# A change to a kernel

A Trainium2 kernel in Tile. Each change is traced through the code before it is run; then its result is given, and at the end why.

## The inputs

From the reference program:

~~~python
kernel_name = 'mk_decoder_preln_d2_seqx_r4_5f9f77'
~~~

The reference program's inputs, by name, type and shape:

~~~text
x: float32 [8, 112, 512]
ctx_2048: float32 [8, 375, 512]
mask_BxS2_ik0: int32 [8, 375]
mask_BxS2_bk0: bool [8, 375]
L0_attn_wq: float32 [512, 512]
L0_attn_bq: float32 [512]
L0_attn_wk: float32 [512, 512]
L0_attn_bk: float32 [512]
L0_attn_wv: float32 [512, 512]
L0_attn_bv: float32 [512]
L0_attn_wo: float32 [512, 512]
L0_attn_bo: float32 [512]
L0_xattn_Wq: float32 [512, 512]
L0_xattn_bq: float32 [512]
L0_xattn_Wk: float32 [512, 512]
L0_xattn_bk: float32 [512]
L0_xattn_Wv: float32 [512, 512]
L0_xattn_bv: float32 [512]
L0_xattn_Wo: float32 [512, 512]
L0_xattn_bo: float32 [512]
L0_xattn_ln_gamma: float32 [512]
L0_xattn_ln_beta: float32 [512]
L0_xattn_residual_scale: float32 []
L0_ffn_ln1_w: float32 [512]
L0_ffn_ln2_w: float32 [512]
L0_ffn_Wq: float32 [512, 4096]
L0_ffn_Wk: float32 [512, 512]
L0_ffn_Wv: float32 [512, 512]
L0_ffn_Wo: float32 [4096, 512]
L0_ffn_Wr: float32 [512, 32]
L0_ffn_expert_bias: float32 [32]
L0_ffn_Wg: float32 [32, 512, 256]
L0_ffn_Wu: float32 [32, 512, 256]
L0_ffn_Wd: float32 [32, 256, 512]
L0_ffn_Wsg: float32 [512, 256]
L0_ffn_Wsu: float32 [512, 256]
L0_ffn_Wsd: float32 [256, 512]
L1_attn_Wq: float32 [512, 512]
L1_attn_Wk: float32 [512, 512]
L1_attn_Wv: float32 [512, 512]
L1_attn_Wo: float32 [512, 512]
L1_attn_learnable_bias: float32 [32, 256]
L1_attn_softmax_offset: float32 [32]
L1_xattn_norm_w: float32 [512]
L1_xattn_wq: float32 [512, 512]
L1_xattn_wk: float32 [512, 512]
L1_xattn_wv: float32 [512, 512]
L1_xattn_wo: float32 [512, 512]
L1_xattn_wg: float32 [512, 512]
L1_ffn_w_gate: float32 [2048, 512]
L1_ffn_w_up: float32 [2048, 512]
L1_ffn_w_down: float32 [512, 2048]
~~~

## The kernel

This version passes the check below. Parts that the changes do not touch are left out, as marked.

~~~python
from contextlib import ExitStack, contextmanager
from functools import partial
from itertools import chain
import numpy as np
import concourse.bass as bass
import concourse.tile as tile
from concourse import mybir
from concourse._compat import with_exitstack
from concourse.masks import make_causal_mask, make_identity
FP = mybir.dt.float32
BF = mybir.dt.bfloat16
U8 = mybir.dt.uint8
# ... lines 13 to 15 left out
AX = mybir.AxisListType
PSUM = bass.MemoryType.PSUM
P = 128
B, S, D = 8, 112, 512
S2 = 375
NT = B * S
NTT = NT // P
HALF = NT // 2
HB = B // 2
KC = D // P
NKC = 3
KEYS = S2 // NKC
TAIL = 96
EARLY = S2 - TAIL
NEXP, NI, TOPK = 32, 256, 8
# ... lines 31 to 33 left out
NROWS = 4
SLOTS_MIN = 66
SLOTS = -(-NBLK // NWB) * NWB
NEG = -1.0e30
STRUCK = -3.0e38
LAG = 5
@with_exitstack
def decoder(ctx: ExitStack, tc: tile.TileContext, a, out: bass.AP):
# ... lines 42 to 58 left out
    V, A, G, T = (Engine(e) for e in (nc.vector, nc.scalar, nc.gpsimd, nc.tensor))
# ... lines 60 to 64 left out
    const = ctx.enter_context(tc.tile_pool(name="const", bufs=1))
    xp = ctx.enter_context(tc.tile_pool(name="xp", bufs=1))
    wp = ctx.enter_context(tc.tile_pool(name="wp", bufs=6))
    act = ctx.enter_context(tc.tile_pool(name="act", bufs=1))
    sm = ctx.enter_context(tc.tile_pool(name="sm", bufs=3))
    rowp = ctx.enter_context(tc.tile_pool(name="rowp", bufs=3))
    work = [None]
    ps = ctx.enter_context(tc.tile_pool(name="ps", bufs=2, space=PSUM))
    @contextmanager
    def phase(name, waits="pool"):
        with tc.tile_pool(name=name, bufs=1, reuse_waits=waits) as stay, tc.tile_pool(
# ... lines 76 to 79 left out
    bank = [ps.tile([P, 512], FP, tag=f"bank{i}", name=f"bank{i}", bufs=1) for i in range(8)]
# ... lines 81 to 86 left out
    def sc_ps():
        return bank[2 + turn("sc")]
    def tp_ps():
        return bank[4 + turn("tp")]
    def o_ps():
        return bank[6:]
# ... lines 93 to 117 left out
    bq0, bk0, bq1, bk1, ln1w, ln2w, normw = (cols[:, 4 * i : 4 * i + 4] for i in range(7))
# ... lines 119 to 124 left out
    ident = const.tile([P, P], FP, tag="ident", name="ident")
# ... lines 126 to 132 left out
    causal4 = causal.unsqueeze(1).to_broadcast([S, 4, S])
    def rsqrt(dst, src, *terms):
        for i, (gain, add) in enumerate(terms):
# ... lines 136 to 143 left out
        for i, (gain, add) in enumerate(terms):
# ... lines 145 to 147 left out
        for _ in range(3):
# ... lines 149 to 153 left out
    def row_scales(src, root=rsqrt, terms=(ONCE,)):
# ... lines 155 to 160 left out
    def normed(dst, src, mvr, scale=None):
        V.tensor_scalar(dst, src, mvr[:, 0:1], mvr[:, 2:3] if scale is None else scale,
                        ALU.subtract, ALU.mult)
    def transpose_tile(hT, src, t, weight=None):
        tp = tp_ps()
        for c in range(KC):
            T.transpose(tp[:, c * P : (c + 1) * P], src[:, c * P : (c + 1) * P], ident)
        dst = hT[:, :, t * P : (t + 1) * P]
        tpv = tp.rearrange("p (c q) -> p c q", c=KC)
        if weight is None:
            A.copy(dst, tpv)
        else:
            V.tensor_tensor(dst, tpv, weight.unsqueeze(2).to_broadcast([P, KC, P]), ALU.mult)
    def normed_rows(bufs=3):
        return rowp.tile([P, D], FP, tag="xn", name="xn", bufs=bufs)
    def layernorm_T(hT, root=rsqrt):
# ... lines 177 to 182 left out
        return act.tile([P, KC, NT], FP, tag="hT", name="hT")
    def matmul_k(dst, lhs, rhs, n=KC):
        for k in range(n):
            T.matmul(dst, lhs(k), rhs(k), start=(k == 0), stop=(k == n - 1))
    def project_T(hT, w, c, half):
        pp = mm_ps()
        matmul_k(
            pp[:, :HALF],
            lambda k: w[:, k, c * P : (c + 1) * P],
            lambda k: hT[:, k, half * HALF : (half + 1) * HALF],
        )
        return pp[:, :HALF]
    def project_T_all(dst, hT, w, bias=None):
        for half in range(2):
# ... lines 197 to 210 left out
    def value_tile(rows, nh, dh, tag, chunks=1):
# ... lines 212 to 214 left out
    def softmax_exp(s, mx):
        V.tensor_tensor(s, s, mx.unsqueeze(2).to_broadcast(list(s.shape)), ALU.subtract)
        A.activation(s, s, AF.Exp)
    def transpose_probs(s, tag):
        tp = tp_ps()
        for j in range(4):
            T.transpose(tp[:S, j * S : (j + 1) * S], s[:, j, :], ident[:S, :S])
        pT = work[0].tile([S, 4, S], FP, tag=tag, name=tag, bufs=3)
        A.copy(pT, tp[:S, : 4 * S].rearrange("p (j q) -> p j q", j=4))
        return pT
# ... lines 225 to 246 left out
    def project_rows(hT, w, t, n=KC):
        pp = mm_ps()
        matmul_k(pp, lambda k: hT[:, k, t * P : (t + 1) * P], lambda k: w[:, k, :], n)
        return pp
    def self_values(hT, w, b, va, nh, dh, bias=None):
        pp = mm_ps()
        matmul_k(pp[:S, :], lambda k: hT[:, k, b * S : (b + 1) * S], lambda k: w[:, k, :])
        src = pp[:S, :].rearrange("p (h e) -> p h e", e=dh)
# ... lines 255 to 262 left out
        for j, sc in enumerate(scores):
# ... lines 264 to 267 left out
            mx = sm.tile([S, 4], FP, tag="mx", name="mx")
# ... lines 269 to 281 left out
        pT = work[0].tile([n, KC, S], FP, tag="pTt", name="pTt", bufs=6)
# ... lines 283 to 293 left out
    def all_of(pieces):
        while True:
            try:
                next(pieces)
            except StopIteration as end:
                return end.value
    def l0_self_attention():
        wq, wk_, wv, wo = (load_w(a[n], n) for n in ("a0_wq", "a0_wk", "a0_wv", "a0_wo"))
        with phase("a0") as p0:
# ... lines 303 to 308 left out
            qT = p0.tile([P, KC, NT], FP, tag="qT", name="qT")
            kT = p0.tile([P, KC, NT], FP, tag="kT", name="kT")
            oT = p0.tile([P, KC, NT], FP, tag="oT", name="oT")
# ... lines 312 to 318 left out
            def project_out():
                for t in range(NTT):
                    while finished[0] * S < (t + 1) * P:
                        yield
                    V.tensor_tensor(x[t], x[t], project_rows(oT, wo, t), ALU.add)
                    yield
# ... lines 325 to 336 left out
            waiting = None
            for b in range(B):
# ... lines 339 to 343 left out
                if waiting is not None:
                    averages_of(oT, *waiting)
                    finished[0] = b
                next(beside)
                waiting = b, va, probs
            averages_of(oT, *waiting)
# ... lines 350 to 355 left out
        kT = work[0].tile([P, KC, S2], FP, tag="kTx", name="kTx", bufs=1)
# ... lines 357 to 388 left out
    def any_early():
        with tc.tile_pool(name="early", bufs=1) as tmp:
# ... lines 391 to 401 left out
        rows = tmp.tile([KEYS, 1], FP, tag="emr", name="emr")
        V.tensor_reduce(rows, mf.rearrange("p b k -> p (b k)"), AX.X, ALU.add)
        one = tmp.tile([KEYS, 1], FP, tag="emo", name="emo")
        G.memset(one, 1.0)
        pp = sc_ps()
# ... lines 407 to 409 left out
        m1 = tmp.tile([1, B, S2], U8, tag="em1", name="em1")
# ... lines 411 to 424 left out
        for half in range(2):
# ... lines 426 to 437 left out
    def l0_cross_attention(early, y):
        wq, wk_, wv, wo = (load_w(a[n], n) for n in ("c0_wq", "c0_wk", "c0_wv", "c0_wo"))
        with phase("c0") as p0:
            qT = p0.tile([P, KC, NT], FP, tag="qT", name="qT")
# ... lines 442 to 471 left out
            oT = p0.tile([P, KC, NT], FP, tag="oT", name="oT")
            project_T_all(qT, hT, wq, bq1)
            hT = new_hT()
            def project_out(t, bank, root):
                pp = bank()
                matmul_k(pp, lambda k: oT[:, k, t * P : (t + 1) * P], lambda k: wo[:, k, :])
                d = work[0].tile([P, D], FP, tag="d", name="d")
                V.scalar_tensor_tensor(d, pp, rs, bo, ALU.mult, ALU.add)
                mvr = row_scales(d, root)
                yield
                V.scalar_tensor_tensor(d, d, mvr[:, 0:1], gamma, ALU.subtract, ALU.mult)
                V.scalar_tensor_tensor(x[t], d, mvr[:, 2:3], x[t], ALU.mult, ALU.add)
                return (yield from block_norm(y, t, root))
# ... lines 485 to 489 left out
            LATE = 4
# ... lines 491 to 496 left out
                den = sm.tile([S, 16], FP, tag="den", name="den")
# ... lines 498 to 504 left out
            def from_last_keys(stay):
# ... lines 506 to 512 left out
                far = stay.tile([TAIL + 1, 4 * S], FP, tag="far", name="far")
# ... lines 514 to 535 left out
                def average(b, va):
                    for j in range(4):
                        pT = pTs[4 * (b % 2) + j]
                        for c in range(KC):
                            h = 4 * c + j
                            T.matmul(po[h // 8][:S, h % 8 * 33 : h % 8 * 33 + 33], pT[:, c, :],
                                     va[:, h, :], start=True, stop=True)
                    return b, outputs(po)
                waiting = turning = None
# ... lines 545 to 548 left out
                with in_order():
                    for b in range(B):
# ... lines 551 to 564 left out
                        if waiting is not None:
                            turning = average(*waiting)
                        go_on(b - 3)
                        waiting = b, va
                    turn_outputs(oT, *turning, tp_ps())
                    turning = average(*waiting)
# ... lines 571 to 573 left out
            def from_all_keys():
                mbias, mscale = mask_terms(a["c0_mask"], KEYS, B * NKC, "ma")
                for b in range(B):
                    kT, cT = context_keys(b, wk_, bk1)
                    qbd = queries_by_head(b)
                    va = context_values(cT, wv, bv)
                    po = o_ps()
                    pending = None
                    for c in range(KC):
                        pT = work[0].tile([KEYS, NKC, 4, S], FP, tag="pTx", name="pTx", bufs=1)
                        for kc in range(NKC):
                            i = b * NKC + kc
                            sc = sc_ps()
# ... lines 587 to 592 left out
                            A.activation(e, e, AF.Exp, bias=mbias[:, i : i + 1],
                                         scale=mscale[:, i : i + 1])
# ... lines 595 to 603 left out
            late = [(all_of(project_out(t, mm_ps, rsqrt)), t) for t in range(LATE, NTT)]
        return hT, late
    def by_early(early, name, last_keys, all_keys):
        n = nc.values_load(early[0:1, 0:1], min_val=0, max_val=B * S2)
        outer = work[0]
        with tc.If(n < 1) as no_early:
            with tc.tile_pool(name=f"{name}s", bufs=1) as stay, tc.tile_pool(name=f"{name}t", bufs=2) as w:
                work[0] = w
                last_keys(stay)
        with no_early.Else():
            with tc.tile_pool(name=f"{name}a", bufs=2) as w:
                work[0] = w
                all_keys()
        work[0] = outer
    far_keys = tc.dram_tile([P, KC, B, TAIL], FP, name="far_keys")
    far_values = tc.dram_tile([TAIL, B, D], FP, name="far_values")
    def last_contexts(pool, half):
        cT = pool.tile([P, HB, KC, TAIL], FP, tag=f"cTk{half}", name=f"cTk{half}")
        for i in range(HB):
            nc.sync.dma_start(cT[:, i], a["ctxT"][half * HB + i][:, :, EARLY:])
        return cT
    def last_keys(contexts, wk_):
        for half, cT in enumerate(contexts):
            bs = slice(half * HB, (half + 1) * HB)
            for c in range(KC):
                pp = mm_ps()
                matmul_k(pp[:, : HB * TAIL], lambda k: wk_[:, k, c * P : (c + 1) * P],
                         lambda k: cT[:, :, k, :])
                kT = normed_rows()
                A.copy(kT[:, : HB * TAIL], pp[:, : HB * TAIL])
                nc.sync.dma_start(far_keys[:, c, bs, :].rearrange("p b k -> p (b k)"),
                                  kT[:, : HB * TAIL])
    def last_values(b, cT, wv):
        pp = tp_ps()
        matmul_k(pp[:TAIL, :], lambda k: cT[:, k, :], lambda k: wv[:, k, :])
        yield
        va = normed_rows()
# ... lines 641 to 646 stand in the diff
        xn = normed_rows()
        normed(xn, x[t], mvr, mvr[:, 3:4])
        shift = sm.tile([P, 1], FP, tag="shift", name="shift", bufs=8)
        V.tensor_scalar(shift, mvr[:, 0:1], mvr[:, 2:3], -1.0, ALU.mult, ALU.mult)
        A.activation(y[t], x[t], AF.Identity, bias=shift, scale=mvr[:, 2:3])
        return xn
    def l0_block(yp, y, hT, late):
        weights = tc.dram_tile([NEXP * P, 3 * KC * NI], FP, name="weights")
        accs = [tc.dram_tile([NT + P, D], FP, name=f"acc{i}") for i in range(2)]
        constants = []
        l0_block_attention(y, hT, late, weights,
                           lambda: constants.extend(expert_constants(yp, accs)))
        l0_block_experts(yp, y, weights, accs, constants)
    def rope_halves(dst, pp):
        src = pp.rearrange("p (b q) -> p b q", q=S)
        d = dst.rearrange("p (b q) -> p b q", q=S)
        V.tensor_tensor(d, src, cos0.unsqueeze(1).to_broadcast([P, HB, S]), ALU.mult)
        qs = work[0].tile([P, HB, S], FP, tag="qs", name="qs")
        for lo, hi in ((0, 64), (64, 0)):
            V.tensor_tensor(
                qs[lo : lo + 64], src[hi : hi + 64],
                sin0[lo : lo + 64].unsqueeze(1).to_broadcast([64, HB, S]), ALU.mult,
            )
# ... lines 670 to 677 stand in the diff
            def project_queries(qT, wq, i):
# ... lines 679 to 740 stand in the diff
                if hg < 7:
# ... lines 742 to 763 stand in the diff
            c = sm.tile([P, 2], FP, tag="rms", name="rms", bufs=8)
            A.activation(sq, src[t], AF.Square, scale=D**-0.5, accum_out=c[:, 0:1])
            rsqrt(c[:, 1:2], c[:, 0:1], ONCE)
            xn = normed_rows()
            V.tensor_scalar_mul(xn, src[t], c[:, 1:2])
            nc.sync.dma_start(rows[t * P : (t + 1) * P, :D], xn)
            transpose_tile(hT, xn, t, weight)
    def expert_constants(pool, accs):
# ... lines 772 to 775 left out
        wgus = wp.tile([P, 2, KC, NI], FP, tag="w", name="wgus")
        wds = wp.tile([P, 2, D], FP, tag="w", name="wds")
# ... lines 778 to 780 left out
        zero = normed_rows()
# ... lines 782 to 785 left out
    def l0_block_experts(yp, y, weights, accs, constants):
        with phase("e0") as p0:
            wbuf = [p0.tile([P, 3, KC * NI], FP, tag=f"wb{i}", name=f"wb{i}") for i in range(NWB - 2)]
            sort = ExitStack()
            sp = sort.enter_context(tc.tile_pool(name="sort", bufs=1))
# ... lines 791 to 807 left out
            part = counted("part", P, 1, 0, 1, 1)
# ... lines 809 to 811 left out
            before = sp.tile([P, P], BF, tag="before", name="before")
            G.affine_select(out=before, in_=ones, compare_op=ALU.is_gt, fill=0.0, base=0,
                            pattern=[[1, P]], channel_multiplier=-1)
            upto = sp.tile([NEXP, NEXP], BF, tag="upto", name="upto")
            G.affine_select(out=upto, in_=ones[:NEXP, :NEXP], compare_op=ALU.is_ge, fill=0.0,
                            base=0, pattern=[[1, NEXP]], channel_multiplier=-1)
# ... lines 818 to 832 left out
            wbuf.append(yp.tile([P, 3, KC * NI], FP, tag="y", name="wby"))
# ... lines 834 to 862 left out
            def fill(n):
                for _ in range(n):
                    next(shared, None)
            def product():
                dst, pg, pu = products.pop(0)
                sg = sp.tile([P, HALF], FP, tag="sg", name="sg", bufs=2)
                A.activation(sg, pg, AF.Silu)
                V.tensor_tensor(dst, sg, pu, ALU.mult)
# ... lines 871 to 877 left out
                    top = sm.tile([P, 8], FP, tag="top", name="top")
# ... lines 879 to 896 left out
                more = sm.tile([NEXP, NTT], FP, tag="more", name="more")
# ... lines 898 to 908 left out
                total = p0.tile([P, 1], I32, tag="total", name="total")
# ... lines 910 to 915 left out
                block = sp.tile([P, SLOTS], FP, tag="block", name="block")
# ... lines 917 to 919 left out
                first = sp.tile([P, NEXP], FP, tag="first", name="first")
# ... lines 921 to 1004 left out
                tok = sp.tile([P, SLOTS], FP, tag="tok", name="tok")
# ... lines 1006 to 1015 left out
                wbuf.append(act.tile([P, 3, KC * NI], FP, tag="hT", name="wbh"))
# ... lines 1017 to 1023 left out
            def turned(i):
                h = rows[i % NROWS]
                tp = tp_ps()
                for c in range(KC):
                    T.transpose(tp[:, c * P : (c + 1) * P], h[:, c * P : (c + 1) * P], ident)
                hbT = work[0].tile([P, KC, P], FP, tag="hbT", name="hbT", bufs=4)
                V.tensor_tensor(
                    hbT, tp.rearrange("p (c q) -> p c q", c=KC),
                    ln2w.unsqueeze(2).to_broadcast([P, KC, P]), ALU.mult,
                )
                return i, hbT
# ... lines 1035 to 1080 left out
            late = sort.enter_context(tc.tile_pool(name="late", bufs=1, reuse_waits="tile"))
# ... lines 1082 to 1086 left out
            def rest(lo):
                with tc.If(blocks > lo):
# ... lines 1089 to 1095 left out
                    if hi < SLOTS:
                        rest(hi)
            rest(SLOTS_MIN)
            with in_order():
                last_keys(contexts, c1_wk)
            for t in range(NTT):
                nc.sync.dma_start(x[t], accs[0][t * P : (t + 1) * P, :])
            odd = yp.tile([P, NTT, D], FP, tag="y", name="odd")
            for t in range(NTT):
# ... lines 1105 to 1155 stand in the diff
        )
        with phase("a1", "tile") as p0:
            qT = p0.tile([P, KC, NT], FP, tag="qT", name="qT")
            rows = p0.tile([S, 32, S], FP, tag="oT", name="rows")
            dist = p0.tile([S, 32, S], FP, tag="dist", name="dist")
            flip = p0.tile([S, S], FP, tag="flip", name="flip")
            G.memset(flip, 0.0)
            G.affine_select(
                out=flip, in_=flip, compare_op=ALU.not_equal, fill=1.0, base=1 - S,
# ... lines 1165 to 1167 left out
            for i in range(4):
                nc.sync.dma_start(
                    rows[:, 8 * i : 8 * i + 8],
# ... lines 1171 to 1196 left out
            kT = p0.tile([P, KC, NT], FP, tag="kT", name="kT")
            oT = p0.tile([P, KC, NT], FP, tag="oT", name="oT")
# ... lines 1199 to 1223 left out
            def project_out(t):
                pp = one_mm_ps()
                matmul_k(pp, lambda k: oT[:, k, t * P : (t + 1) * P], lambda k: wo[:, k, :])
                yield
                V.tensor_tensor(x[t], x[t], pp, ALU.add)
                yield
# ... lines 1230 to 1267 left out
            def divide(n):
                if not 0 <= n < STEPS:
                    return
                den = sm.tile([S, 4, KC], FP, tag="den", name="den")
                for j, s in enumerate(probs[n]):
                    V.tensor_reduce(den[:, j, :], s, AX.X, ALU.add)
                V.tensor_tensor(den, den, sinks[n], ALU.add)
                rec = sm.tile([S, 4, KC], FP, tag="rec", name="rec")
                V.reciprocal(rec, den)
                for j, s in enumerate(probs[n]):
                    G.tensor_tensor(s, s, rec[:, j, :].unsqueeze(2).to_broadcast([S, KC, S]),
                                    ALU.mult)
# ... lines 1280 to 1285 left out
                pT = work[0].tile([S, KC, S], FP, tag="pT", name="pT", bufs=12)
# ... lines 1287 to 1298 left out
            def average(b):
                pTs, pv = turned.pop(b), tp_ps()
                for c in range(KC):
                    for i in range(2):
                        for j in range(4):
                            va = vas[b % 2][i][:, 4 * c + j].rearrange("p i e -> p (i e)")
                            T.matmul(pv[32 * j : 32 * j + 32, c * S : (c + 1) * S], va,
                                     pTs[4 * i + j][:, c, :], start=(i == 0), stop=(i == 1))
                yield
                A.copy(oT[:, :, b * S : (b + 1) * S],
                       pv[:, : KC * S].rearrange("p (c q) -> p c q", c=KC))
                yield
# ... lines 1311 to 1385 left out
    def l1_cross_attention(early, hT):
        wg, wq, wo = (load_w(a[n], n) for n in ("c1_wg", "c1_wq", "c1_wo"))
        with phase("c1", "tile") as p0:
# ... lines 1389 to 1391 left out
            qT = p0.tile([P, KC, NT], FP, tag="qT", name="qT")
# ... lines 1393 to 1400 left out
            oT = p0.tile([P, KC, NT], FP, tag="oT", name="oT")
# ... lines 1402 to 1413 left out
            def project_out(t):
                pp = project_rows(oT, wo, t)
                yield
                V.scalar_tensor_tensor(gate[t], gate[t], 1.0, pp, ALU.add, ALU.mult)
                V.scalar_tensor_tensor(x[t], gate[t], 0.5, x[t], ALU.mult, ALU.add)
                yield
# ... lines 1420 to 1423 left out
            LATE = 5
# ... lines 1425 to 1457 left out
                def divide(b):
                    den = sm.tile([S, 4, KC], FP, tag="den", name="den")
                    for j, s in enumerate(probs[b]):
                        V.tensor_reduce(den[:, j, :], s, AX.X, ALU.add)
                    rec = sm.tile([S, 4, KC], FP, tag="rec4", name="rec4")
                    V.reciprocal(rec, den)
                    for j, s in enumerate(probs[b]):
                        G.tensor_tensor(s, s, rec[:, j, :].unsqueeze(2).to_broadcast([S, KC, TAIL]),
                                        ALU.mult)
# ... lines 1467 to 1469 left out
                def average(b):
                    pv, pTs = tp_ps(), turned.pop(b)
                    for c in range(KC):
                        for j in range(4):
                            h = 4 * c + j
                            T.matmul(
                                pv[32 * j : 32 * j + 32, c * S : (c + 1) * S],
                                va[:, b, 32 * h : 32 * h + 32], pTs[j][:, c, :],
                                start=True, stop=True,
                            )
                    A.mul(oT[:, :, b * S : (b + 1) * S],
                          pv[:, : KC * S].rearrange("p (c q) -> p c q", c=KC), masks[b][1])
# ... lines 1482 to 1512 left out
            def from_all_keys():
                wk_, wv = load_w(a["c1_wk"], "c1_wk"), load_w(a["c1_wv"], "c1_wv")
# ... lines 1515 to 1518 left out
                for b in range(B):
                    tok = slice(b * S, (b + 1) * S)
                    kT, cT = context_keys(b, wk_, None)
                    va = context_values(cT, wv, None)
                    mbias, some = mask_of(b, 0, "mbias")
                    po = o_ps()
                    def probabilities(c):
                        s = work[0].tile([S, 4, S2], FP, tag="sx", name="sx", bufs=1)
                        for j in range(4):
                            rows = slice(32 * j, 32 * j + 32)
                            sc = sc_ps()
# ... lines 1530 to 1535 left out
                        mx = sm.tile([S, 4], FP, tag="mx", name="mx")
# ... lines 1537 to 1539 left out
                    def average(c, s):
                        pT = work[0].tile([KEYS, NKC, 4, S], FP, tag="pTx", name="pTx", bufs=1)
                        for kc in range(NKC):
                            tp = tp_ps()
                            for j in range(4):
                                T.transpose(
                                    tp[:KEYS, j * S : (j + 1) * S],
                                    s[:, j, kc * KEYS : (kc + 1) * KEYS], ident[:S, :S],
                                )
                            A.copy(pT[:, kc], tp[:KEYS, : 4 * S].rearrange("p (j q) -> p j q", j=4))
                        context_average(po, c, pT, va)
                    for c in range(KC):
                        average(*probabilities(c))
                    finish(b, po, some)
                for t in range(LATE):
                    all_of(project_out(t))
            by_early(early, "c1", from_last_keys, from_all_keys)
            for t in range(LATE, NTT):
                all_of(project_out(t))
    def l1_feed_forward():
        with phase("f1") as p0:
# ... lines 1561 to 1590 stand in the diff
                    def take_gate(m, half, pp, more):
                        g = gates[m, half] = gp.tile([P, HALF], FP, tag="g", name="g", bufs=7)
                        if more is not None:
                            V.tensor_tensor(g, pp, more, ALU.add)
                            pp = g
                        A.activation(g, pp, AF.Silu)
                    def take_up(m, half, pp, more):
                        d = dst[:, m, half * HALF : (half + 1) * HALF]
                        g = gates[m, half]
                        if more is None:
                            V.tensor_tensor(d, pp, g, ALU.mult)
                        else:
                            V.tensor_tensor(more, pp, more, ALU.add)
                            G.tensor_tensor(d, more, g, ALU.mult)
                    yield projected(wg, p, (bank[0], bank[1], bank[2]), take_gate)
                    yield projected(wu, p, (bank[3], bank[4], bank[5]), take_up)
# ... lines 1607 to 1620 left out
            with tc.tile_pool(name="down", bufs=1) as dp:
                columns = [wp.tile([P, 8, NI], FP, tag="w", name="colsum") if i < 2 else
# ... lines 1623 to 1627 left out
                po = bank[6]
# ... lines 1629 to 1631 left out
                def two_tiles(p):
                    top, bottom = rows_of(2 * p), rows_of(2 * p + 1)
                    rows = [dp.tile([P, 8, P], FP, tag=f"rowsum{i}", name="rowsum", bufs=2)
                            for i in range(4)]
                    row_sums(lambda i: rows[i], top, bottom, G)
                    copies = [dp.tile([P, NI], FP, tag=f"ucopy{i}", name="ucopy", bufs=2)
                              for i in range(3)]
                    def take(m, n, pp, more):
                        d = x[2 * p + m][:, n * NI : (n + 1) * NI]
                        if more is not None:
                            G.tensor_tensor(d, d, more, ALU.add)
                        V.tensor_tensor(d, d, pp, ALU.add)
# ... lines 1644 to 1652 left out
    with tc.tile_pool(name="y", bufs=1) as yp:
# ... lines 1654 to 1701 left out
    for n, src in (("wq", "Wq"), ("wk", "Wk"), ("wv", "Wv"), ("wo", "Wo")):
# ... lines 1703 to 1715 left out
    for n, src in (("wg", "Wg"), ("wu", "Wu"), ("wd", "Wd")):
# ... lines 1717 to 1725 left out
    for n, src in (("wg", "w_gate"), ("wu", "w_up")):
# ... lines 1727 to 1744 left out
~~~

## The check

Each version is built for the chip and then run in the instruction-level simulator with its race detector on. The run must end, and the outputs must be finite and agree with the reference within bounds. A version can fail by a data race, a semaphore race, a deadlock, NaN or inf, wrong values, a read of memory that it has not written, or a refusal by the build. The simulator fills memory that was never written with NaN and refuses most reads of bytes that still belong to an earlier tile. Tile gives a tile its slot at its first write; tiles of one tag take their slots in the order in which the code first writes them, while other ready work may be reordered; a deadlock over slots is found when the kernel is built.

## Change 1, to the kernel above

~~~diff
--- before.py
+++ after.py
@@ -641,6 +641,67 @@
         A.copy(va[:TAIL], pp[:TAIL, :])
         nc.sync.dma_start(far_values[:, b, :], va[:TAIL])
         yield
+    def row_sums(dst, top, bottom, eng):
+        eng.tensor_tensor(dst(0), bottom[0], bottom[1], ALU.add)
+        eng.tensor_tensor(dst(1), dst(0), top[0], ALU.subtract)
+        eng.tensor_tensor(dst(2), top[0], bottom[0], ALU.subtract)
+        eng.tensor_tensor(dst(3), top[1], dst(1), ALU.subtract)
+    def column_sums(dst, left, right, eng):
+        eng.tensor_tensor(dst(0), right[0], left[0], ALU.subtract)
+        eng.tensor_tensor(dst(1), right[1], dst(0), ALU.subtract)
+        eng.tensor_tensor(dst(2), right[1], right[0], ALU.subtract)
+        eng.tensor_tensor(dst(3), left[1], dst(1), ALU.subtract)
+    def seven_products(banks, n, terms, top, bottom, rows, left, right, columns, copies, take):
+        a, b, c = (bank[:, :n] for bank in banks)
+        def product(dst, lhs, rhs, first=False, part=None):
+            for k in range(terms) if part is None else part:
+                T.matmul(dst, lhs(k), rhs(k), start=first and k == 0, stop=k == terms - 1,
+                         skip_group_check=True)
+        def copied(i):
+            A.copy(copies[i], a)
+            return copies[i]
+        product(a, top[0], left[0], first=True)
+        m1 = copied(0)
+        yield
+        product(c, rows[0], columns[0], first=True)
+        yield
+        product(a, rows[1], columns[1])
+        u2 = copied(1)
+        yield
+        few = range(terms if terms < 4 else terms // 2)
+        product(b, top[1], left[1], first=True, part=few)
+        if terms < 4:
+            take(0, 0, b, m1)
+        yield
+        product(a, rows[2], columns[2])
+        u3 = copied(2)
+        yield
+        take(1, 1, c, u3)
+        if terms >= 4:
+            product(b, top[1], left[1], part=range(len(few), terms))
+            take(0, 0, b, m1)
+        product(a, bottom[1], columns[3])
+        take(1, 0, a, None)
+        yield
+        product(c, rows[3], right[1])
+        take(0, 1, c, u2)
+    def in_turn(products):
+        last = iter(())
+        for one in products:
+            next(one)
+            all_of(last)
+            for _ in range(4):
+                next(one)
+            last = one
+        all_of(last)
+    def of(block):
+        return lambda k: block[:, k, :]
+    def blocks_of(w, p):
+        return [[w[:, 2 * k : 2 * k + 2, (2 * p + m) * P : (2 * p + m + 1) * P] for k in range(2)]
+                for m in range(2)]
+    def halves_of(hT):
+        return [[hT[:, 2 * k : 2 * k + 2, half * HALF : (half + 1) * HALF] for k in range(2)]
+                for half in range(2)]
     def block_norm(y, t, root):
         mvr = row_scales(x[t], root, (ONCE, twice(1e-5)))
         yield
@@ -670,8 +731,14 @@
         G.tensor_tensor(d, d, qs, ALU.add)
     def l0_block_attention(y, hT, late, weights, prepare):
         wk_, wv = load_w(a["f0_wk"], "f0_wk"), load_w(a["f0_wv"], "f0_wv")
+        far_k = tc.dram_tile([2, P, NT], FP, name="far_k")
+        far_v = tc.dram_tile([S, B, 2 * P], FP, name="far_v")
+        far_x = tc.dram_tile([NT, D], FP, name="far_x")
         with phase("f0", "tile") as p0:
-            kT = p0.tile([P, 4, NT], FP, tag="kT", name="kT")
+            def new_keys():
+                return p0.tile([P, NT], FP, tag="kT", name="kT", bufs=2)
+            def new_values():
+                return p0.tile([S, B, P], FP, tag="v", name="v", bufs=2)
             def new_queries(hg):
                 qT = p0.tile([P, 4, NT], FP, tag="qT", name="qT", bufs=2)
                 return qT, load_w(a["f0_wq"][hg], "f0_wq")
@@ -679,62 +746,159 @@
                 half, j = i // 4, i % 4
                 rope_halves(qT[:, j, half * HALF : (half + 1) * HALF], project_T(hT, wq, j, half))
             qT, wq = new_queries(0)
-            v = p0.tile([S, B, D], FP, tag="v", name="v")
-            for half in range(2):
-                for g in range(4):
-                    rope_halves(kT[:, g, half * HALF : (half + 1) * HALF], project_T(hT, wk_, g, half))
-                for j in range(4):
-                    project_queries(qT, wq, 4 * half + j)
-                if half == 0:
-                    for xn, t in late:
-                        transpose_tile(hT, xn, t, ln1w)
+            keys, values = [None, None], [new_values(), new_values()]
+            for j in range(4):
+                project_queries(qT, wq, j)
+            for xn, t in late:
+                transpose_tile(hT, xn, t, ln1w)
+            for t in range(NTT):
+                nc.sync.dma_start(far_x[t * P : (t + 1) * P, :], x[t])
+            for g in (3, 2, 1, 0):
+                kT = new_keys()
+                for half in range(2):
+                    rope_halves(kT[:, half * HALF : (half + 1) * HALF], project_T(hT, wk_, g, half))
+                if g < 2:
+                    keys[g] = kT
+                else:
+                    nc.sync.dma_start(far_k[g - 2], kT)
+                project_queries(qT, wq, 7 - g)
             for b in range(B):
                 pp = mm_ps()
                 matmul_k(pp[:S, :], lambda k: hT[:, k, b * S : (b + 1) * S], lambda k: wv[:, k, :])
-                A.copy(v[:, b, :], pp[:S, :])
-            def probabilities(hg, qT, b):
-                sc = sc_ps()
+                for g in range(2):
+                    A.copy(values[g][:, b, :], pp[:S, g * P : (g + 1) * P])
+                far = normed_rows()
+                V.tensor_copy(far[:S, : 2 * P], pp[:S, 2 * P :])
+                nc.sync.dma_start(far_v[:, b, :], far[:S, : 2 * P])
+            left, right = halves_of(hT)
+            tokens = [[right[0][:, kk, :] for kk in range(2)]] + [
+                [x[2 * i + kk][:, :HALF] for kk in range(2)] for i in range(3)
+            ]
+            for kk in range(2):
+                t, (b00, b10), (b01, b11) = [one[kk] for one in tokens], *(
+                    [b[:, kk, :] for b in half] for half in (left, right))
+                V.tensor_tensor(t[2], b11, b01, ALU.subtract)
+                V.tensor_tensor(t[0], b01, b00, ALU.subtract)
+                V.tensor_tensor(t[1], b11, t[0], ALU.subtract)
+                V.tensor_tensor(t[3], b10, t[1], ALU.subtract)
+            turns_of = {"ac": 0}
+            def product_banks():
+                turns_of["ac"] += 1
+                i = 2 * (turns_of["ac"] % 2)
+                return bank[i], bank[4], bank[i + 1]
+            def query_products(qT, wq, p):
+                top, bottom = blocks_of(wq, p)
+                sums = p0.tile([P, 4, 2, P], FP, tag="qsum", name="qsum", bufs=2)
+                row_sums(lambda i: sums[:, i], top, bottom, G)
+                yield
+                copies = [normed_rows()[:, :HALF] for _ in range(3)]
+                def take(m, half, pp, more):
+                    if more is not None:
+                        V.tensor_tensor(more, pp, more, ALU.add)
+                        pp = more
+                    rope_halves(qT[:, 2 * p + m, half * HALF : (half + 1) * HALF], pp)
+                yield from seven_products(
+                    product_banks(), HALF, 2, [of(w) for w in top], [of(w) for w in bottom],
+                    [of(sums[:, i]) for i in range(4)], [of(h) for h in left],
+                    [of(h) for h in right], [lambda kk, t=t: t[kk] for t in tokens], copies, take,
+                )
+                yield
+            def output_sums(wo):
+                sums = wp.tile([P, 4, 2, NI], FP, tag="w", name="osum")
+                column_sums(lambda i: sums[:, i],
+                            *([wo[:, 2 * k : 2 * k + 2, n * NI : (n + 1) * NI] for k in range(2)]
+                              for n in range(2)), V)
+                return sums
+            def output_products(oT, wo, columns, p):
+                top, bottom = ([oT[:, 2 * k : 2 * k + 2, (2 * p + m) * P : (2 * p + m + 1) * P]
+                                for k in range(2)] for m in range(2))
+                sums = p0.tile([P, 4, 2, P], FP, tag="osums", name="osums", bufs=2)
+                row_sums(lambda i: sums[:, i], top, bottom, G)
+                yield
+                copies = [p0.tile([P, NI], FP, tag=f"oc{i}", name="oc", bufs=1) for i in range(3)]
+                def take(m, n, pp, more):
+                    d = y[2 * p + m][:, n * NI : (n + 1) * NI]
+                    if more is not None:
+                        G.tensor_tensor(d, d, more, ALU.add)
+                    V.tensor_tensor(d, d, pp, ALU.add)
+                yield from seven_products(
+                    product_banks(), NI, 2, [of(o) for o in top], [of(o) for o in bottom],
+                    [of(sums[:, i]) for i in range(4)],
+                    *([of(wo[:, 2 * k : 2 * k + 2, n * NI : (n + 1) * NI]) for k in range(2)]
+                      for n in range(2)),
+                    [of(columns[:, i]) for i in range(4)], copies, take,
+                )
+                yield
+            def last_output(oT, wo):
+                yield
+                t = NTT - 1
+                pp = product_banks()[1]
+                for k in range(KC):
+                    T.matmul(pp, oT[:, k, t * P : (t + 1) * P], wo[:, k, :],
+                             start=(k == 0), stop=(k == KC - 1))
+                    if k == KC - 1:
+                        V.tensor_tensor(y[t], y[t], pp, ALU.add)
+                    yield
+            def scores(hg, qT, b):
                 tok = slice(b * S, (b + 1) * S)
                 for j in range(4):
-                    T.matmul(
-                        sc[:S, j * S : (j + 1) * S], qT[:, j, tok], kT[:, hg // 2, tok],
-                        start=True, stop=True,
-                    )
+                    T.matmul(bank[5][:S, j * S : (j + 1) * S], qT[:, j, tok], keys[hg // 2 % 2][:, tok],
+                             start=True, stop=True)
                 s = work[0].tile([S, 4, S], FP, tag="s", name="s", bufs=4)
                 V.scalar_tensor_tensor(
-                    s, sc[:S, : 4 * S].rearrange("p (j q) -> p j q", j=4),
-                    128.0**-0.5, causal4, ALU.mult, ALU.add,
+                    s, bank[5][:S, : 4 * S].rearrange("p (j q) -> p j q", j=4),
+                    -(128.0**-0.5), causal4, ALU.mult, ALU.subtract,
                 )
-                mx = sm.tile([S, 4], FP, tag="mx", name="mx")
-                V.tensor_reduce(mx, s, AX.X, ALU.max)
-                softmax_exp(s, mx)
+                mn = sm.tile([S, 4], FP, tag="mx", name="mn")
+                V.tensor_reduce(mn, s, AX.X, ALU.min)
                 den = sm.tile([S, 4], FP, tag="den", name="den")
-                V.tensor_reduce(den, s, AX.X, ALU.add)
+                for j in range(4):
+                    A.activation(s[:, j, :], s[:, j, :], AF.Exp, bias=mn[:, j : j + 1], scale=-1.0,
+                                 accum_out=den[:, j : j + 1])
+                return s, den
+            def divide(s, den):
                 rec = sm.tile([S, 4], FP, tag="rec", name="rec")
                 V.reciprocal(rec, den)
                 G.tensor_tensor(s, s, rec.unsqueeze(2).to_broadcast([S, 4, S]), ALU.mult)
-                return s
-            outs = o_ps()
-            def average(hg, oT, b, s):
-                pT = transpose_probs(s, "pT")
-                po = outs[b % 2]
-                kv = hg // 2
-                T.matmul(
-                    po[:, : 4 * S], v[:, b, kv * P : (kv + 1) * P],
-                    pT.rearrange("p j q -> p (j q)"), start=True, stop=True,
-                )
+            def turned(s):
+                for j in range(4):
+                    T.transpose(bank[6][:S, j * S : (j + 1) * S], s[:, j, :], ident[:S, :S])
+                pT = work[0].tile([S, 4, S], FP, tag="pT", name="pT", bufs=2)
+                A.copy(pT, bank[6][:S, : 4 * S].rearrange("p (j q) -> p j q", j=4))
+                return pT
+            def average(hg, oT, b, pT):
+                po = bank[7]
+                T.matmul(po[:, : 4 * S], values[hg // 2 % 2][:, b, :],
+                         pT.rearrange("p j q -> p (j q)"), start=True, stop=True)
                 A.copy(
                     oT[:, :, b * S : (b + 1) * S], po[:, : 4 * S].rearrange("p (j q) -> p j q", j=4)
                 )
-            def project_out(oT, wo, t):
-                V.tensor_tensor(y[t], y[t], project_rows(oT, wo, t), ALU.add)
-            halves = [a[n].rearrange("e p k n -> (e p) (k n)") for n in ("e0_wg", "e0_wu", "e0_wd")]
+            experts = [a[n].rearrange("e p k n -> (e p) (k n)") for n in ("e0_wg", "e0_wu", "e0_wd")]
             def gather_weights(step, s):
                 r = slice(step * P // 2, (step + 1) * P // 2)
                 nc.sync.dma_start(weights[step * P // 2 : step * P // 2 + 1, :: KC * NI], s[:1, 0, :3])
-                for i, src in enumerate(halves):
+                for i, src in enumerate(experts):
                     nc.sync.dma_start(weights[r, i * KC * NI : (i + 1) * KC * NI], src[r, :])
-            waiting, finished = [], []
+            fills, ready, spent = [], [], [0]
+            def make_ready():
+                for pieces, _ in fills[:2]:
+                    if pieces not in ready:
+                        ready.append(pieces)
+                        next(pieces)
+            def add(pieces, cost):
+                fills.append((pieces, cost))
+                make_ready()
+            def fill(upto):
+                while fills and spent[0] < upto:
+                    pieces, cost = fills[0]
+                    try:
+                        next(pieces)
+                        spent[0] += cost
+                    except StopIteration:
+                        fills.pop(0)
+                        make_ready()
+            QUERY, OUTPUT = 150, 86
+            waiting, rest = [], None
             for hg in range(8):
                 wo = load_w(a["f0_wo"][hg], "f0_wo")
                 oT = p0.tile([P, 4, NT], FP, tag="oT", name="oT", bufs=2)
@@ -742,22 +906,50 @@
                     qT_next, wq = new_queries(hg + 1)
                 else:
                     prepare()
+                if rest:
+                    add(output_products(*rest, 1), OUTPUT)
+                if hg < 7:
+                    add(query_products(qT_next, wq, 0), QUERY)
+                if rest:
+                    add(output_products(*rest, 2), OUTPUT)
+                    add(last_output(*rest[:2]), OUTPUT)
+                if hg < 7:
+                    add(query_products(qT_next, wq, 1), QUERY)
+                total = spent[0] + 2 * 7 * QUERY * (hg < 7) + (14 + 4) * OUTPUT * (hg > 0) + 7 * OUTPUT
+                each = (total - spent[0]) / (3 * B)
+                base = spent[0]
                 for b in range(B):
-                    waiting.append((hg, oT, b, probabilities(hg, qT, b)))
-                    gather_weights(hg * B + b, waiting[-1][3])
-                    if hg < 7:
-                        project_queries(qT_next, wq, b)
-                    if len(waiting) > 2:
-                        average(*waiting.pop(0))
-                    if b < NTT:
-                        finished.append((oT, wo, b))
-                    if len(finished) > LAG:
-                        project_out(*finished.pop(0))
-                qT = qT_next
+                    if b == 3 and hg in (2, 4):
+                        kv = hg // 2 + 1
+                        keys[kv % 2], values[kv % 2] = new_keys(), new_values()
+                        nc.sync.dma_start(keys[kv % 2], far_k[kv - 2])
+                        nc.sync.dma_start(values[kv % 2], far_v[:, :, (kv - 2) * P : (kv - 1) * P])
+                    s, den = scores(hg, qT, b)
+                    waiting.append((hg, oT, b, s))
+                    gather_weights(hg * B + b, s)
+                    fill(base + each * (3 * b + 1))
+                    one = waiting.pop(0) if len(waiting) > 2 else None
+                    if one:
+                        pT = turned(one[3])
+                    fill(base + each * (3 * b + 2))
+                    if one:
+                        average(*one[:3], pT)
+                    divide(s, den)
+                    if b == 4:
+                        columns = output_sums(wo)
+                    if b == 5:
+                        add(output_products(oT, wo, columns, 0), OUTPUT)
+                    fill(base + each * (3 * b + 3))
+                qT, rest = qT_next, (oT, wo, columns)
             for one in waiting:
-                average(*one)
-            for one in finished:
-                project_out(*one)
+                fill(spent[0] + 200)
+                average(*one[:3], turned(one[3]))
+            add(output_products(*rest, 1), OUTPUT)
+            add(output_products(*rest, 2), OUTPUT)
+            add(last_output(*rest[:2]), OUTPUT)
+            fill(10**6)
+            for t in range(NTT):
+                nc.sync.dma_start(x[t], far_x[t * P : (t + 1) * P, :])
     def rmsnorm_rows_T(hT, rows, src, weight):
         for t in range(NTT):
             sq = sc_ps()
@@ -1105,51 +1297,6 @@
                 nc.sync.dma_start(odd[:, t, :], accs[1][t * P : (t + 1) * P, :])
                 V.tensor_tensor(x[t], x[t], odd[:, t, :], ALU.add)
             sort.close()
-    def row_sums(dst, top, bottom, eng):
-        eng.tensor_tensor(dst(0), bottom[0], bottom[1], ALU.add)
-        eng.tensor_tensor(dst(1), dst(0), top[0], ALU.subtract)
-        eng.tensor_tensor(dst(2), top[0], bottom[0], ALU.subtract)
-        eng.tensor_tensor(dst(3), top[1], dst(1), ALU.subtract)
-    def column_sums(dst, left, right, eng):
-        eng.tensor_tensor(dst(0), right[0], left[0], ALU.subtract)
-        eng.tensor_tensor(dst(1), right[1], dst(0), ALU.subtract)
-        eng.tensor_tensor(dst(2), right[1], right[0], ALU.subtract)
-        eng.tensor_tensor(dst(3), left[1], dst(1), ALU.subtract)
-    def seven_products(banks, n, terms, top, bottom, rows, left, right, columns, copies, take):
-        a, b, c = (bank[:, :n] for bank in banks)
-        def product(dst, lhs, rhs, first=False, part=None):
-            for k in range(terms) if part is None else part:
-                T.matmul(dst, lhs(k), rhs(k), start=first and k == 0, stop=k == terms - 1,
-                         skip_group_check=True)
-        def copied(i):
-            A.copy(copies[i], a)
-            return copies[i]
-        few = range(terms if terms < 4 else terms // 2)
-        product(a, top[0], left[0], first=True)
-        m1 = copied(0)
-        yield
-        product(c, rows[0], columns[0], first=True)
-        product(a, rows[1], columns[1])
-        u2 = copied(1)
-        product(b, top[1], left[1], first=True, part=few)
-        product(a, rows[2], columns[2])
-        u3 = copied(2)
-        yield
-        take(1, 1, c, u3)
-        product(b, top[1], left[1], part=range(len(few), terms))
-        take(0, 0, b, m1)
-        product(a, bottom[1], columns[3])
-        take(1, 0, a, None)
-        product(c, rows[3], right[1])
-        take(0, 1, c, u2)
-    def in_turn(products):
-        last = iter(())
-        for one in products:
-            next(one)
-            all_of(last)
-            next(one)
-            last = one
-        all_of(last)
     def l1_self_attention():
         wq, wk_, wv, wo, c1_wv = (
             load_w(a[n], n) for n in ("a1_wq", "a1_wk", "a1_wv", "a1_wo", "c1_wv")
@@ -1561,30 +1708,23 @@
             hT = new_hT()
             layernorm_T(hT)
             h = p0.tile([P, 16, NT], FP, tag="hid", name="hid")
-            def of_hT(k, half):
-                return lambda kk: hT[:, 2 * k + kk, half * HALF : (half + 1) * HALF]
-            def of(block):
-                return lambda kk: block[:, kk, :]
             with ExitStack() as pools:
                 gp = pools.enter_context(tc.tile_pool(name="gates", bufs=1))
                 tokens = [gp.tile([P, 2, HALF], FP, tag=f"tok{i}", name=f"tok{i}") for i in range(4)]
+                left, right = halves_of(hT)
                 for kk in range(2):
-                    column_sums(lambda i: tokens[i][:, kk, :],
-                                *([of_hT(k, half)(kk) for k in range(2)] for half in range(2)), V)
+                    column_sums(lambda i: tokens[i][:, kk, :], [b[:, kk, :] for b in left],
+                                [b[:, kk, :] for b in right], V)
                 def projected(w, p, banks, take):
-                    def block(m, k):
-                        c = (2 * p + m) * P
-                        return w[:, 2 * k : 2 * k + 2, c : c + P]
+                    top, bottom = blocks_of(w, p)
                     sums = gp.tile([P, 4, 2, P], FP, tag="sums", name="sums", bufs=3)
-                    row_sums(lambda i: sums[:, i], *([block(m, k) for k in range(2)] for m in range(2)),
-                             G)
+                    row_sums(lambda i: sums[:, i], top, bottom, G)
                     copies = [gp.tile([P, HALF], FP, tag=f"copy{i}", name="copy", bufs=2)
                               for i in range(3)]
                     return seven_products(
-                        banks, HALF, 2, *([of(block(m, k)) for k in range(2)] for m in range(2)),
-                        [of(sums[:, i]) for i in range(4)],
-                        *([of_hT(k, half) for k in range(2)] for half in range(2)),
-                        [of(t) for t in tokens], copies, take,
+                        banks, HALF, 2, [of(w) for w in top], [of(w) for w in bottom],
+                        [of(sums[:, i]) for i in range(4)], [of(h) for h in left],
+                        [of(h) for h in right], [of(t) for t in tokens], copies, take,
                     )
                 def gates_and_ups(wg, wu, p, dst):
                     gates = {}
~~~

### Trace

1. The hunks, in order.
 - Hunk 1 moves `row_sums`, `column_sums`, `seven_products` and `in_turn` up. It adds yields, runs `take(0, 0, b, m1)` early when terms < 4, and adds `of`, `blocks_of` and `halves_of`.
 - Hunk 2 adds the DRAM tiles `far_k`, `far_v` and `far_x`. The tag `kT` becomes two [P, NT] slots and `v` becomes two [S, B, P] slots.
 - Hunk 3 rewrites the f0 attention. Token sums go in hT and x[0..5], products use banks 0-4, scores bank 5, transposes bank 6 and averages bank 7. New tags are `qsum`, `osums` and `oc0..2`, plus `osum` under tag `w`. A fill queue (`fills`, `ready`, `spent`) drives the pieces.
 - Hunk 4 gives the head loop its costs, the reloads of keys and values, and the tail that restores x.
 - Hunk 5 removes the old helpers. Hunk 6 makes `projected` in f1 use the new ones.

2. `seven_products` with terms 2. `a` opens with `first=True` and takes rows[1]·columns[1], rows[2]·columns[2] and bottom[1]·columns[3], with copies m1, u2 and u3 taken between. `c` opens with rows[0]·columns[0], gives `take(1, 1, c, u3)`, then adds rows[3]·right[1]. `b` has `few = range(2)`, so its product is complete before `take(0, 0, b, m1)`. Each `start` falls in its own bank (0, 4, 1 or 2, 4, 3), so no `first_mm` clears another open group. The algebra is that of the removed body.

3. Does f1 keep its order? `in_turn` now makes one next, drains the last product, then makes four more. That reaches the fifth yield, after u3; the old second yield also stood after u3. The rest is drained later, so this closes.

4. Token sums in place: `tokens[0]` is `right[0]`, so b01 is overwritten. `t[2] = b11 - b01` comes first, then `t[0] = b01 - b00`, then t[1] and t[3]. `seven_products` reads left[0], left[1] and right[1], never right[0]. Keys, values and all eight query pieces of head group 0 are traced before. x[t] goes to `far_x` first and returns at the end. Whether the left-out lines of `expert_constants` read x at hg = 7 cannot be seen.

5. Key slots. g = 3 and 2 are stored to `far_k`; g = 1 and 0 stay. At hg = 2, b = 3, keys[0] is replaced. Its last read was scores at hg = 1, b = 7. values[0] was last read by the average of (1, 7), which is popped at hg = 2, b = 1. A slot is free for each, since Tile draws from the free pool. At hg = 4 the same holds for index 1. No wait cycle appears.

6. Slots of `w`, six of 8192 bytes. `osum` is 4·2·256·4 = 8192 bytes. At hg = 7, b = 4 the live ones are wo(6), wo(7), wgus, wds and osum(7): five, provided wq(7) is finished, which step 8 tests.

7. New operands. In the query `take`, `more` is an SBUF copy, and `rope_halves` then multiplies `src[hi : hi + 64]` by `sin0[lo : lo + 64]`, start partitions 64 and 0. Formerly src was PSUM. The Trainium skill (VectorE: DVE Perf Modes) says that two SBUF tensor inputs in different quadrants can hang with a later instruction, and that the compiler back end refuses a `tensor_tensor` of that kind. Tile, however, accepts it and adds the waits for it. Whether the build of this check includes that back-end test is not shown, so a refusal stays possible rather than established.

8. Fill accounting. After the uncosted first next, a query product makes 6 yields in `seven_products` and one outer yield, so 7 costed steps. An output product also makes 7, and `last_output` 4. For hg 1 to 6 the amount is 2100 + 18·86 + 602 = 4250, and `each` is 177.08. The last target, base + 24·each, is the total, so query product 1 is complete before scores of hg + 1. The trailing yield leaves nothing in the final StopIteration. wq(7) is thus done in hg = 6.

9. When is oT complete for each output product? `waiting` has lag two: iteration b averages b - 2. Product p = 0 is added at b = 5, after average(3). It reads tokens 0..255, so b up to 2: fine. Product p = 1 is added at the next hg and reads tokens 256..511, b up to 4. Averages up to 5 exist: fine.

10. Product p = 2 reads tiles 4 and 5, tokens 512..767. Batch 6 owns tokens 672..783, so average(6) is needed. That one runs in the next hg at b = 0, after the second fill. When does `row_sums` of p = 2 run? It stands before the first yield of `output_products`, so it runs in `make_ready`, as soon as the generator is among `fills[:2]`.

11. Middle trip, hg = 1..6. The queue is [exhausted out0, out1, query0, out2, last, query1]. out2 enters the first two only when out1 is popped, after 602. The targets are 177, 354 and 531 in b = 0, then 708 in b = 1. The pop falls in b = 1's first fill, after average(6) in b = 0. This is tight but correct. `last_output` reads tokens 768..895 after that, once average(7) has run in b = 1.

12. Last trip, hg = 7. Both `if hg < 7` adds are skipped, so the queue is [exhausted out0, out1, out2, last], or without the first entry if it has already been popped. If popped, `add(output_products(*rest, 2), OUTPUT)` itself makes out2 ready at once. If not, the first fill of b = 0 has upto = base + 89.58 above `spent`. `next(pieces)` raises StopIteration, `fills.pop(0)` runs, and `make_ready` calls next on out2.

13. That fill stands before `one = waiting.pop(0) ...`, `turned(one[3])` and `average(*one[:3], pT)`. At that moment `waiting` holds (6, 6), (6, 7) and (7, 0). So `row_sums` is traced with `bottom[0]` and `bottom[1]`, oT[:, 0:2] and oT[:, 2:4] at tokens 640..767, while columns 672..767 of hg 6's oT have no writer yet. `eng.tensor_tensor(dst(0), bottom[0], bottom[1], ALU.add)` reads them on GpSimd. Tile orders the later average after this read as a write after read, so no schedule repairs it.

14. What is in those bytes? oT has two slots, and hg 6 takes one that held an older head group's oT. Columns 672..767 therefore still belong to that earlier tile, which the simulator refuses to read. If the slot were compared by value only, the result would be wrong sums.

15. The tail. All averages precede `add(output_products(*rest, 1), OUTPUT)`, and `fill(10**6)` drains the rest. It closes, as do the scores: the min of the negated values with bias mn and scale -1 gives exp(mn - s), which equals exp(score - max).

16. Ranking. The early `row_sums` of out2 at hg = 7 is certain on every schedule. The `rope_halves` operands come second: they would be met earlier, at the build, but only if the build applies the back end's test. The forecast is a refused read of bytes in oT that its own tile has not written.

Verdict before the run: it reads memory that it has not written, or goes out of bounds (chance of passing: 6 in 100).

### Result

The version read memory that it had not written, or went out of bounds.

~~~text
RuntimeError: Attempt to read data for sbuf tensor oT_6740 (id: 1041) accessed memory that's potentially conflicting with
  - oT_5872 (line 904, id: 893)
~~~

## Trying a fix

Steps 12 to 14 found it. `oT_6740` is the tile whose read is refused, likely head group 6's `oT`. The older tile is `oT_5872` (line 904). The repair must hold out2's first `next` at `hg` 7 until batch 6's average is traced.

~~~diff
--- before.py
+++ after.py
@@ -911,5 +911,5 @@
                 if hg < 7:
                     add(query_products(qT_next, wq, 0), QUERY)
-                if rest:
+                if rest and hg < 7:
                     add(output_products(*rest, 2), OUTPUT)
                     add(last_output(*rest[:2]), OUTPUT)
@@ -920,4 +920,7 @@
                 base = spent[0]
                 for b in range(B):
+                    if b == 1 and hg == 7:
+                        add(output_products(*rest, 2), OUTPUT)
+                        add(last_output(*rest[:2]), OUTPUT)
                     if b == 3 and hg in (2, 4):
                         kv = hg // 2 + 1
~~~

At `hg` 7, b = 0 averages batch 6, and only then is out2 created. By then out1 has spent about 344 of its 602, so the queue is not empty. `last_output` starts after 1204, long after batch 7's average in b = 1. Order, costs and the count of `w` slots stay as they were. What remains is a second fault in left-out lines, such as a use of x in `expert_constants`, or in the restore of x. Chance of passing: 84 in 100.

The patched version passed the check.

The patched version passed, so holding output 2 until `b` = 1 of `hg` 7 cures the order; it was not run on a chip. It gives up only the early `row_sums` of output 2 in that trip. Trips 1 to 6 still rest on the cost arithmetic, where output 1 is popped in `b` = 1. The message names no head group, but the patch moves only work of `hg` = 7, whose `rest` holds head group 6's `oT`, and it passes; so the refused read is of that tile.

## Why change 1 failed

The rule is that most reads of bytes which still belong to an earlier tile are refused; it comes from the check's own statement. What runs before a generator's first `yield` is traced when `make_ready` starts it, whatever has been averaged.

At the start of `hg` = 7, 6·8 + 6 = 54 averages are traced, and batch 6 is the 55th. Before the change, `LAG` protected these reads: `project_out` for tile 5 was traced in `b` = 3 of the next head group, after batch 6's average in `b` = 0.

On a chip (not run) the code gives the same order: stale values enter `rows` and then `y`, since the average is traced after the read.

The trace in hindsight. No correction to the deciding steps is needed: 10, 12 and 13 hold. Recounted: 2100 + 1548 + 602 = 4250, a 24th is 177.08; 2150/24 = 89.58; output 1 is popped in `b` = 1 for `hg` 1 to 6.

Step 7's doubt about `rope_halves` is settled for this check: the failing build reached the simulator, and the patched version keeps those operands and passes. The Trainium skill still says the compiler back end refuses a `tensor_tensor` of that kind. Step 4 left `expert_constants` open as a left-out part; the pass shows no fault there in this check.

To carry over. When a kernel issues work through a cost-driven queue of generators, trace what runs before each first `yield`, and recount in the last trip, where omitted entries let a later generator start before its producers are traced.
